# Two conditioned transformer layers, the second with an expert-choice feed-forward

A Trainium2 kernel in raw Bass, and a series of changes to it. Each change is traced through the code, then its result is given.

The kernel runs a FiLM-conditioned single-head layer on four sequences of 256 tokens, then a second layer with 16 heads and eight experts. Each engine has its own program, and counting semaphores are the only order between them. The 16 heads are taken as eight pairs by `run_pairs`, which gives the PE, ScalarE, VectorE and gpsimd the same sequence of slots: a prologue, a `Fori` loop over pairs and an epilogue. In a slot the PE makes scores, projections, transposes and value products in fixed PSUM banks. ScalarE takes exponentials and copies, VectorE takes maxima, sums and normalisation, and gpsimd normalises queries and keys in place in `qk_raw`.

## The inputs

The reference program's inputs, by name, type and shape:

~~~text
x: float32 [4, 256, 128]
cond_1024: float32 [4, 128]
L0_cond_norm1_w: float32 [128]
L0_cond_film1_w: float32 [128, 256]
L0_cond_film1_b: float32 [256]
L0_cond_q_w: float32 [128, 128]
L0_cond_q_b: float32 [128]
L0_cond_k_w: float32 [128, 128]
L0_cond_k_b: float32 [128]
L0_cond_v_w: float32 [128, 128]
L0_cond_v_b: float32 [128]
L0_cond_proj_w: float32 [128, 128]
L0_cond_proj_b: float32 [128]
L0_cond_norm2_w: float32 [128]
L0_cond_film2_w: float32 [128, 256]
L0_cond_film2_b: float32 [256]
L0_cond_mlp_w1: float32 [128, 512]
L0_cond_mlp_b1: float32 [512]
L0_cond_mlp_w2: float32 [512, 128]
L0_cond_mlp_b2: float32 [128]
L1_cond_W_ada: float32 [128, 128]
L1_cond_b_ada: float32 [128]
L1_cond_ln1_g: float32 [128]
L1_cond_ln1_b: float32 [128]
L1_cond_Wqkv: float32 [3072, 128]
L1_cond_qn_g: float32 [64]
L1_cond_qn_b: float32 [64]
L1_cond_kn_g: float32 [64]
L1_cond_kn_b: float32 [64]
L1_cond_Wout: float32 [128, 1024]
L1_cond_mlp_g: float32 [128]
L1_cond_mlp_b: float32 [128]
L1_cond_Wgate: float32 [8, 128]
L1_cond_fc1s: float32 [8, 512, 128]
L1_cond_b1s: float32 [8, 512]
L1_cond_fc2s: float32 [8, 128, 512]
L1_cond_b2s: float32 [8, 128]
~~~

## The kernel

This version passes the check below. Parts that the changes do not touch are left out, as marked.

~~~python
import concourse.bass as bass
from concourse import mybir
from contextlib import ExitStack
B, N, D = 4, 256, 128
TOK = B * N
P = 128
NT = TOK // P
TB = N // P
FF = 4 * D
FC = FF // P
H, HD = 16, 64
NP = H // 2
UP = 2 * B
E, DD = 8, 512
EC = DD // P
CAP = TOK // E
GR = P // E
VD = HD + 1
EPS0, EPS1 = 1e-6, 1e-5
SCALE0 = float(D) ** -0.5
COLS = {}
for _name, _n in (("norm1_w", 1), ("film1_b", 2), ("q_b", 1), ("k_b", 1), ("v_b", 1), ("norm2_w", 1),
                  ("film2_b", 2), ("mlp_b1", FC), ("b_ada", 1), ("ln1_g", 1), ("ln1_b", 1), ("qn_g", 1),
                  ("qn_b", 1), ("kn_g", 1), ("kn_b", 1), ("mlp_g", 1), ("mlp_b", 1), ("b1s", E * EC)):
    COLS[_name] = sum(n for _, n in COLS.values()), _n
NCOL = sum(n for _, n in COLS.values())
SHIFTS = [28] + list(range(24, -1, -4))
NR = len(SHIFTS)
CONST32 = {"ident": (0, P), "iota": (P, P), "step": (2 * P, NR)}
NCONST = 2 * P + NR
NORM_SLOTS = [(2 * b + 3, 1, b) for b in range(B)]
SUM_SLOTS = [(2 * b + 4, 1, b) for b in range(B - 1)] + [(2, 0, B - 1)]
TURN_SLOTS = [(2 * b + 5, 1, b) for b in range(B - 1)] + [(3, 0, B - 1)]
def in_range(p, dp):
    return not isinstance(p, int) or 0 <= p + dp < NP
def has_unit(p, s):
    return not isinstance(p, int) or 0 <= UP * p + s < UP * NP
def wait(eng, semaphore, value):
    if not isinstance(value, int) or value > 0:
        eng.wait_ge(semaphore, value)
def run_pairs(eng, slot_):
    for s in range(2, 2 + UP):
        slot_(-1, s)
    with eng.Fori(0, NP - 1) as p:
        for s in range(2, 2 + UP):
            slot_(p, s)
    for s in range(2, 2 + UP):
        slot_(NP - 1, s)
def conditioned_sequence_kernel(nc, x, cols, cond, film1_w, film2_w, wqkvp0, w_ada, mlp_w1, mlp_w2, rows,
                                wqkv, wout, wgate, fc1, fc2, b2s, const32, consti, constm, out):
    f32, bf16, f16, i32 = mybir.dt.float32, mybir.dt.bfloat16, mybir.dt.float16, mybir.dt.int32
    ALU, ACT, AX = mybir.AluOpType, mybir.ActivationFunctionType, mybir.AxisListType
    ds = bass.ds
    ctx = ExitStack()
    with ctx:
        def sb(name, shape, dt=f32):
            return ctx.enter_context(nc.sbuf_tensor(name, shape, dt))
        def sem(name):
            return ctx.enter_context(nc.semaphore(name))
        PS = ctx.enter_context(nc.psum_tensor("banks", [P, 8, 512], f32))
        cols_sb = sb("cols_sb", [P, NCOL])
        cond_sb = sb("cond_sb", [P, B])
        film_w = [sb("film1_sb", [P, 2 * D]), sb("film2_sb", [P, 2 * D])]
        w0 = sb("w0", [P, 4, D])
        wada_sb = sb("wada_sb", [P, D])
        w1_sb = sb("w1_sb", [P, FF])
        w2_sb = sb("w2_sb", [P, FC, D])
        rows_sb = sb("rows_sb", [P, 2, D])
        wqkv_sb = sb("wqkv_sb", [P, NP, 3, P])
        wout_sb = sb("wout_sb", [P, NP, D])
        wgate_sb = sb("wgate_sb", [P, E])
        fc1_sb = sb("fc1_sb", [P, E, DD])
        fc2_sb = sb("fc2_sb", [P, E, EC, D])
        b2_sb = sb("b2_sb", [P, E, D])
        c32 = sb("c32", [P, NCONST])
        ci = sb("ci", [P, NR + 1], i32)
        cm = sb("cm", [P, 3, P])
        identb = sb("identb", [P, P], bf16)
        iotab = sb("iotab", [P, P], bf16)
        blockb = sb("blockb", [P, P], bf16)
        ident = c32[:, 0:P]
        mhalf = sb("mhalf", [P, 2 * 4])
        def col(name, i=0):
            o = COLS[name][0] + i
            return cols_sb[:, o:o + 1]
        x0 = y_out = sb("x0_out", [P, NT, D])
        x2 = sb("x2", [P, NT, D])
        x3 = sb("x3", [P, NT, D])
        xn = [sb(f"xn{i}", [P, NT, D]) for i in range(2)]
        hT0 = sb("hT0", [P, TOK])
        hT = [hT0, hT0, sb("hT2", [P, TOK])]
        sq = sb("sq", [P, 2, D])
        ss = [sb("ss0", [P, NT]), sb("ss1", [P, NT])]
        rs = [sb(f"rs{i}", [P, NT]) for i in range(4)]
        var = [sb(f"var{i}", [P, NT]) for i in range(4)]
        stats = sb("stats", [P, 2, NT, 6])
        mv = sb("mv", [P, 2, NT, 2])
        silu = sb("silu", [P, 4, B])
        film1c = sb("film1c", [P, 2])
        fA = [sb("fA0", [P, B]), sb("fA1", [P, B])]
        fB = [sb(f"fB{i}", [P, B]) for i in range(3)]
        qbs = sb("qbs", [P, 1])
        nm0 = sb("nm0", [P, B, TB])
        reuse_a, reuse_b, reuse_c = sb("reuse_a", [P, NP * TOK]), sb("reuse_b", [P, FC * TOK]), \
            sb("reuse_c", [P, 6 * TOK])
        p0 = reuse_a[:, 0:2 * TOK].rearrange("p (b t m) -> p b t m", b=B, t=TB)
        sum0 = sb("sum0", [P, B, TB])
        rec0 = sb("rec0", [P, B, TB])
# ... lines 109 to 114 left out
        OH = reuse_b[:, :].bitcast(bf16).rearrange("p (t e c) -> p t e c", t=NT, e=E)
        def part(i):
            return reuse_c[:, i * TOK:(i + 1) * TOK]
        def rows_of(ap):
            return ap.rearrange("p (t d) -> p t d", d=D)
# ... lines 120 to 200 left out
        def tiles(t, b):
            return t[:, b * TB:(b + 1) * TB, :]
        block = ctx.enter_context(nc.Block())
        @block.sync
        def _(sp):
# ... lines 206 to 211 left out
            sp.dma_start(w2_sb[:, :, :], mlp_w2).then_inc(mlp_in, 16)
            sp.dma_start(wqkv_sb[:, :, :, :], wqkv).then_inc(qkvw_in, 16)
            sp.dma_start(wout_sb[:, :, :], wout).then_inc(out_in, 16)
            sp.dma_start(wgate_sb[:, :], wgate).then_inc(out_in, 16)
            sp.dma_start(ci[:, :], consti).then_inc(out_in, 16)
            sp.dma_start(cm[:, :, :], constm).then_inc(out_in, 16)
            sp.dma_start(b2_sb[:, :, :], b2s).then_inc(fc_in, 16)
            sp.dma_start(fc1_sb[:, :, :], fc1).then_inc(fc_in, 16)
            sp.dma_start(fc2_sb[:, :, :, :], fc2).then_inc(fc_in, 16)
            ov = out.rearrange("(t p) d -> p t d", p=P)
# ... lines 222 to 226 left out
        def _(pool):
            steps = [0]
            def rstd(dst, tmp, src, scale, eps, done):
                n = src.shape[1]
                nc.gpsimd.tensor_scalar(tmp, src, scale, eps, ALU.mult, ALU.add).then_inc(pool_step, 1)
                steps[0] += 1
                pool.wait_ge(pool_step, steps[0])
                nc.gpsimd.tensor_tensor(dst, tmp, mhalf[:, 0:n], ALU.pow).then_inc(done, 1)
            nc.gpsimd.memset(mhalf[:, :], -0.5).then_inc(mhalf_rdy, 1)
            nc.gpsimd.memset(vv[:, :, :, HD:VD], 1.0).then_inc(ones_rdy, 1)
            nc.gpsimd.memset(zero[:, :], 0.0).then_inc(ones_rdy, 1)
            pool.wait_ge(mhalf_rdy, 1)
            for b in range(B):
                pool.wait_ge(ss_rdy[0], b + 1)
                sl = slice(b * TB, (b + 1) * TB)
                rstd(rs[0][:, sl], var[0][:, sl], ss[0][:, sl], 1.0 / D, EPS0, rs_rdy[0])
            pool.wait_ge(l0_in, 32)
            for b in range(B):
                pool.wait_ge(x_in[b], 16)
                nc.gpsimd.tensor_tensor(tiles(xpb, b), tiles(x0, b),
                                        rows_sb[:, 0:1, :].broadcast_to([P, TB, D]), ALU.add).then_inc(xpb_rdy, 1)
            pool.wait_ge(wsum_rdy, 1)
            nc.gpsimd.tensor_tensor(wqkv_sb[:, :, 0:2, :].rearrange("p a g (h c) -> p a (g h) c", c=HD),
                                    wqkv_sb[:, :, 0:2, :].rearrange("p a g (h c) -> p a (g h) c", c=HD),
                                    wmean[:, :, :].unsqueeze(3).broadcast_to([P, NP, 4, HD]),
                                    ALU.add).then_inc(wc_rdy, 1)
            for b in range(B):
                sl = slice(b * TB, (b + 1) * TB)
                pool.wait_ge(ss_rdy[1], b + 1)
                rstd(rs[1][:, sl], var[1][:, sl], ss[1][:, sl], 1.0 / D, EPS0, rs_rdy[1])
                pool.wait_ge(x1_rdy, b + 1)
                nc.gpsimd.tensor_tensor(tiles(x1b, b), tiles(x1, b),
                                        rows_sb[:, 1:2, :].broadcast_to([P, TB, D]), ALU.add).then_inc(x1b_rdy, 1)
            for b in range(B):
                sl = slice(b * TB, (b + 1) * TB)
                pool.wait_ge(ss_rdy[2], b + 1)
                rstd(rs[2][:, sl], var[2][:, sl], mv[:, 0, sl, 1], 1.0, EPS1, rs_rdy[2])
            def slot_(p, s, late=True, early=True):
                for s0, dp, b in NORM_SLOTS:
                    if s != s0 or not in_range(p, dp):
                        continue
                    g = 4 * p + 4 * dp + b
                    pool.wait_ge(qkv_copied, 2 * g + 2)
                    raw = qk_raw[:, b * TB:(b + 1) * TB, :]
                    nc.gpsimd.tensor_tensor(qk_sq[:, :, :], raw, raw, ALU.mult).then_inc(sq_rdy, 1)
                    pool.wait_ge(var_rdy, g + 1)
                    nc.gpsimd.tensor_tensor(qk_rs[:, :], qk_var[:, :], mhalf[:, :], ALU.pow).then_inc(rs1_rdy, 1)
                    pool.wait_ge(rs1_rdy, g + 1)
                    nc.gpsimd.tensor_tensor(
                        raw.rearrange("p t (h c) -> p (t h) c", c=HD),
                        raw.rearrange("p t (h c) -> p (t h) c", c=HD),
                        qk_rs[:, :].unsqueeze(2).broadcast_to([P, 4 * TB, HD]), ALU.mult).then_inc(qkn_rdy, 1)
            run_pairs(pool, slot_)
            pool.wait_ge(ss_rdy[3], 1)
            rstd(rs[3][:, :], var[3][:, :], mv[:, 1, :, 1], 1.0, EPS1, rs_rdy[3])
            pool.wait_ge(xn3_rdy, 1)
            nc.gpsimd.tensor_copy(xh[:, 0, :, :], xn[1][:, :, :]).then_inc(xh_rdy, 1)
            pool.wait_ge(xh_rdy, 1)
            nc.gpsimd.tensor_tensor(xh[:, 1, :, :], xn[1][:, :, :], xh[:, 0, :, :],
                                    ALU.subtract).then_inc(xh_rdy, 1)
        def experts_pe(pe, mm, tr):
            pe.wait_ge(out_in, 64)
            pe.wait_ge(ot_rdy, 4 * NP)
            for t in range(NT):
                for a in range(NP):
# ... lines 292 to 339 left out
            for e in range(E + 2):
# ... lines 341 to 366 left out
                if e >= 2:
# ... lines 368 to 370 left out
                    for t in range(NT):
                        for j in range(3):
                            last = mm(PS[:, 6 + t // 4, (t % 4) * D:(t % 4 + 1) * D],
                                      ohT[:, f % 2, t * P:(t + 1) * P], y3[:, f % 2, j, :],
                                      start=(f == 0 and t % 4 == 0 and j == 0), stop=(f == E - 1 and j == 2),
                                      skip_group_check=True)
                    last.then_inc(sc_mm, 1)
        @block.tensor
        def _(pe):
            mm, tr = nc.tensor.matmul, nc.tensor.transpose
            pe.wait_ge(film_in, 64)
            for i in range(2):
                for j in range(2):
                    o = 4 * (2 * i + j)
                    last = mm(PS[:, 7, o:o + B], film_w[i][:, j * D:(j + 1) * D], cond_sb[:, :],
                              start=True, stop=True)
            last.then_inc(film_mm, 1)
            pe.wait_ge(const_in, 32)
            def transposes(i, src, bank):
                for b in range(B):
                    pe.wait_ge(xn_rdy[i], b + 1)
                    for t in range(TB):
                        last = tr(PS[:, bank(b), t * P:(t + 1) * P], src[:, b * TB + t, :], ident)
                    last.then_inc(t_done[i], 1)
            transposes(0, xn[0], lambda b: b)
            pe.wait_ge(silu_rdy, 1)
            pe.wait_ge(film_rdy, 1)
            mm(PS[:, 7, 0:B], wada_sb[:, :], silu[:, 3, :], start=True, stop=True).then_inc(ada_mm, 1)
            pe.wait_ge(l0_in, 32)
            for b in range(B):
                pe.wait_ge(h_rdy[0], b + 1)
                if b == B - 1:
                    pe.wait_ge(film_rdy, 2)
                h = hT[0][:, b * N:(b + 1) * N]
                mm(PS[:, 4 + b, 0:N], w0[:, 0, :], h, start=True, stop=True)
                mm(PS[:, 4 + b, N:2 * N], w0[:, 1, :], h, start=True, stop=True)
# ... lines 407 to 438 left out
            for b in range(B):
                pe.wait_ge(h_rdy[1], b + 1)
                for c in range(FC):
                    last = mm(PS[:, b + 4 * (c // 2), (c % 2) * N:(c % 2 + 1) * N], w1_sb[:, c * P:(c + 1) * P],
                              hT[1][:, b * N:(b + 1) * N], start=True, stop=True)
                    if c % 2:
                        last.then_inc(up_mm, 1)
            for b in range(B):
                pe.wait_ge(gel_rdy, b + 1)
                for t in range(TB):
                    for c in range(FC):
                        last = mm(PS[:, b, t * P:(t + 1) * P],
                                  gel[:, c, b * N + t * P:b * N + (t + 1) * P], w2_sb[:, c, :],
                                  start=(c == 0), stop=(c == FC - 1))
                last.then_inc(down_mm, 1)
            transposes(2, xn[0], lambda b: 4 + b)
            pe.wait_ge(wc_rdy, 1)
            pe.wait_ge(qkvw_in, 16)
            pe.wait_ge(h_rdy[2], B)
            def scores(p, s, b, hh):
                u = UP * p + s
                pe.wait_ge(qk_rdy, 4 * (p + s // UP) + b + 1)
                wait(pe, exp_rdy, u - 1)
                hs = slice(hh * HD, (hh + 1) * HD)
                for t in range(TB):
                    last = mm(PS[:, s % 2, t * N:(t + 1) * N], qT[hs, b, t * P:(t + 1) * P], kT[hs, b, :],
                              start=True, stop=True)
                last.then_inc(s_mm, 1)
            def make_qkv(p, t):
                g = 8 * p + t
                wait(pe, qkv_copied, g)
                h = hT[2][:, t * P:(t + 1) * P]
                pp = slice(p, p + 1) if isinstance(p, int) else ds(p, 1)
                mm(PS[:, 4, 0:2 * P], h, wqkv_sb[:, pp, 0:2, :], start=True, stop=True)
                mm(PS[:, 4, 2 * P:3 * P], h, wqkv_sb[:, pp, 2, :], start=True, stop=True).then_inc(qkv_mm, 1)
            def turn_probs(p, s):
                u = UP * p + s
                pe.wait_ge(exp_rdy, u + 1)
                wait(pe, pt_rdy, u - 1)
                for m in range(TB):
                    for t in range(TB):
                        last = tr(PS[:, 2 + s % 2, m * N + t * P:m * N + (t + 1) * P],
                                  pr[:, s % 2, t, m * P:(m + 1) * P], ident)
                last.then_inc(pt_mm, 1)
            def turn_qk(p, b):
                g = 4 * p + b
                pe.wait_ge(qkn_rdy, g + 1)
                wait(pe, qk_rdy, g)
                for i in range(2):
                    for t in range(TB):
                        last = tr(PS[:, 5, i * N + t * P:i * N + (t + 1) * P], qk_raw[:, b * TB + t, i * P:(i + 1) * P],
                                  ident)
                last.then_inc(qkt_mm, 1)
            def values(p, s):
                u, b, hh = UP * p + s, (s % UP) // 2, s % 2
                pe.wait_ge(pt_rdy, u + 1)
                wait(pe, o_rdy, u)
                for t in range(TB):
                    for m in range(TB):
                        last = mm(PS[:, 6, t * VD:(t + 1) * VD], pT[:, s % 2, m, t * P:(t + 1) * P],
                                  vv[:, b * TB + m, hh, :], start=(m == 0), stop=(m == TB - 1))
                last.then_inc(pv_mm, 1)
            def turn_out(p, b):
                g = 4 * p + b
                pe.wait_ge(o_rdy, 2 * g + 2)
                if isinstance(p, int):
                    wait(pe, ot_rdy, g)
                for t in range(TB):
                    last = tr(PS[:, 7, t * P:(t + 1) * P], on[:, b * TB + t, :], ident)
                last.then_inc(ot_mm, 1)
            pe.wait_ge(ones_rdy, 2)
            def slot_(p, s):
                if has_unit(p, s + 1):
                    scores(p, s + 1, (s + 1) % UP // 2, (s + 1) % 2)
                if has_unit(p, s - 1):
                    values(p, s - 1)
                if in_range(p, 1):
                    make_qkv(p + 1, s - 2)
                if has_unit(p, s):
                    turn_probs(p, s)
                for s0, dp, b in TURN_SLOTS:
                    if s == s0 and in_range(p, dp):
                        turn_qk(p + dp, b)
                if s in (3, 5, 7, 9) and in_range(p, 0):
                    turn_out(p, (s - 3) // 2)
            run_pairs(pe, slot_)
            experts_pe(pe, mm, tr)
        @block.scalar
        def _(act):
            av = nc.scalar.activation
            act.dma_start(cols_sb[:, :], cols).then_inc(film_in, 16)
            act.dma_start(cond_sb[:, :], cond).then_inc(film_in, 16)
            act.dma_start(film_w[0][:, :], film1_w).then_inc(film_in, 16)
            act.dma_start(film_w[1][:, :], film2_w).then_inc(film_in, 16)
            act.dma_start(c32[:, :], const32).then_inc(const_in, 16)
            act.dma_start(wada_sb[:, :], w_ada).then_inc(const_in, 16)
            act.wait_ge(film_in, 64)
            av(silu[:, 0, :], cond_sb[:, :], ACT.Exp, scale=-1.0).then_inc(silu_exp, 1)
            def turned(i, bank, scale, bias):
                for b in range(B):
                    act.wait_ge(t_done[i], b + 1)
                    av(hT[i][:, b * N:(b + 1) * N], PS[:, bank(b), 0:N], ACT.Identity, scale=scale(b),
                       bias=bias(b)).then_inc(h_rdy[i], 1)
            act.wait_ge(film_rdy, 1)
            turned(0, lambda b: b, lambda b: fA[0][:, b:b + 1], lambda b: fB[0][:, b:b + 1])
            for b in range(B):
                act.wait_ge(qkv0_mm, b + 1)
                av(qT0[:, b * N:(b + 1) * N], PS[:, 4 + b, 0:N], ACT.Identity, scale=SCALE0, bias=qbs[:, :])
                av(kT0[:, b * N:(b + 1) * N], PS[:, 4 + b, N:2 * N], ACT.Identity,
                   bias=col("k_b")).then_inc(qk0_rdy, 1)
            for b in range(B):
                act.wait_ge(nm0_rdy, b + 1)
                for t in range(TB):
                    last = av(p0[:, b, t, :], PS[:, 4 + b, t * N:(t + 1) * N], ACT.Exp, bias=nm0[:, b, t:t + 1],
                              accum_out=sum0[:, b, t:t + 1])
                last.then_inc(exp0_rdy, 1)
            for b in range(B):
                act.wait_ge(o0_mm, b + 1)
                av(oT0[:, b * N:(b + 1) * N], PS[:, 4 + b, 0:N], ACT.Identity, bias=col("v_b")).then_inc(o0_rdy, 1)
            turned(1, lambda b: 4 + b, lambda b: fA[1][:, b:b + 1], lambda b: fB[1][:, b:b + 1])
            for b in range(B):
                for c in range(FC):
                    if c % 2 == 0:
                        act.wait_ge(up_mm, 2 * b + c // 2 + 1)
                    last = av(gel[:, c, b * N:(b + 1) * N], PS[:, b + 4 * (c // 2), (c % 2) * N:(c % 2 + 1) * N],
                              ACT.Gelu, bias=col("mlp_b1", c))
                last.then_inc(gel_rdy, 1)
            act.wait_ge(film_rdy, 3)
            turned(2, lambda b: 4 + b, lambda b: col("ln1_g"), lambda b: fB[2][:, b:b + 1])
            def copy_qkv(p, t):
                g = 8 * p + t
                act.wait_ge(qkv_mm, g + 1)
                av(qk_raw[:, t, :], PS[:, 4, 0:2 * P], ACT.Copy)
                av(vv[:, t, :, 0:HD], PS[:, 4, 2 * P:3 * P].rearrange("p (h c) -> p h c", c=HD),
                   ACT.Copy).then_inc(qkv_copied, 1)
            def exps(p, s):
                u = UP * p + s
                act.wait_ge(nm_rdy, u + 1)
                wait(act, pt_mm, u - 1)
                for t in range(TB):
                    last = av(pr[:, s % 2, t, :], PS[:, s % 2, t * N:(t + 1) * N], ACT.Exp,
                              bias=nm[:, s % 2, t:t + 1])
                last.then_inc(exp_rdy, 1)
            def norm_qk(p, b):
                g = 4 * p + b
                act.wait_ge(qkt_mm, g + 1)
                av(qT[:, b, :], PS[:, 5, 0:N], ACT.Identity, scale=qg8[:, 0:1], bias=qg8[:, 1:2])
                av(kT[:, b, :], PS[:, 5, N:2 * N], ACT.Identity, scale=col("kn_g"),
                   bias=col("kn_b")).then_inc(qk_rdy, 1)
            def copy_out(p, b):
                g = 4 * p + b
                act.wait_ge(ot_mm, g + 1)
                pp = slice(p, p + 1) if isinstance(p, int) else ds(p, 1)
                av(oT[:, pp, b * N:(b + 1) * N], PS[:, 7, 0:N], ACT.Copy).then_inc(ot_rdy, 1)
            def slot_(p, s):
                if has_unit(p, s + 1):
                    exps(p, s + 1)
                if in_range(p, 1):
                    copy_qkv(p + 1, s - 2)
                for s0, dp, b in TURN_SLOTS:
                    if s == s0 and in_range(p, dp):
                        norm_qk(p + dp, b)
                if s in (3, 5, 7, 9) and in_range(p, 0):
                    copy_out(p, (s - 3) // 2)
            act.wait_ge(ones_rdy, 2)
            run_pairs(act, slot_)
            for i in range(2):
                act.wait_ge(x3t_mm, i + 1)
                av(x3T[:, 512 * i:512 * (i + 1)], PS[:, 2 + i, :], ACT.Copy).then_inc(x3t_rdy, 1)
            act.wait_ge(lsub_rdy, 1)
            av(lexp[:, :, :], lsub[:, :, :], ACT.Exp).then_inc(lexp_rdy, 1)
            for i in range(2):
                act.wait_ge(gt_mm, i + 1)
                av(V[:, 512 * i:512 * (i + 1)], PS[:, 5 + i, :], ACT.Copy).then_inc(v_rdy, 1)
            act.wait_ge(nmr_rdy, 1)
            for t in range(NT):
                last = av(xn[1][:, t, :], x3[:, t, :], ACT.Identity, scale=rs[3][:, t:t + 1], bias=nmr[:, t:t + 1])
            last.then_inc(xn3_rdy, 1)
            for i in range(2):
                act.wait_ge(gath_mm, i + 1)
                av(gT[:, 4 * i:4 * i + 4, :], PS[:, i, :].rearrange("p (e c) -> p e c", c=CAP), ACT.Identity,
                   scale=col("mlp_g"), bias=col("mlp_b")).then_inc(g_rdy, 1)
            for e in range(E):
                act.wait_ge(fc1_mm, e + 1)
                if e >= 2:
                    act.wait_ge(fc2_mm, e - 1)
                for c in range(EC):
                    last = av(hid[:, e % 2, c, :], PS[:, e % 2, c * CAP:(c + 1) * CAP], ACT.Gelu_apprx_tanh,
# ... lines 627 to 629 left out
        def _(dve):
# ... lines 631 to 633 left out
            def link(ins):
                ins.then_inc(dve_step, 1)
                steps[0] += 1
                dve.wait_ge(dve_step, steps[0])
            def squares(i, src, b):
                for t in range(TB):
                    n = b * TB + t
                    if n >= 2 or i:
                        dve.wait_ge(dve_step, steps[0])
                    last = nc.vector.tensor_tensor_reduce(out=sq[:, t, :], in0=src[:, n, :], in1=src[:, n, :],
                                                          scale=1.0, scalar=0.0, op0=ALU.mult, op1=ALU.add,
                                                          accum_out=ss[i][:, n:n + 1])
                last.then_inc(ss_rdy[i], 1)
            def scaled(i, src, dst, b):
                dve.wait_ge(rs_rdy[i], b + 1)
                for t in range(TB):
                    n = b * TB + t
                    last = ts(dst[:, n, :], src[:, n, :], rs[i][:, n:n + 1], None, ALU.mult)
                last.then_inc(xn_rdy[i], 1)
# ... lines 653 to 659 left out
            link(nc.vector.reciprocal(silu[:, 2, :], silu[:, 1, :]))
            tt(silu[:, 3, :], cond_sb[:, :], silu[:, 2, :], ALU.mult).then_inc(silu_rdy, 1)
            ts(film1c[:, 0:1], col("film1_b", 0), 1.0, None, ALU.add)
            ts(film1c[:, 1:2], col("film2_b", 0), 1.0, None, ALU.add)
# ... lines 664 to 672 left out
            dve.wait_ge(ada_mm, 1)
            ts(fB[2][:, :], PS[:, 7, 0:B], col("b_ada"), col("ln1_b"), ALU.add, ALU.add).then_inc(film_rdy, 1)
            for b in range(B):
                dve.wait_ge(qkv0_mm, b + 1)
# ... lines 677 to 691 left out
            link(red(wsum[:, :, :], wqkv_sb[:, :, 0:2, :].rearrange("p a g (h c) -> p a (g h) c", c=HD), AX.X,
                     ALU.add))
            ts(wmean[:, :, :], wsum[:, :, :], -1.0 / HD, None, ALU.mult).then_inc(wsum_rdy, 1)
            for b in range(B):
                dve.wait_ge(proj_mm, b + 1)
                dve.wait_ge(xpb_rdy, b + 1)
                tt(tiles(x1, b), PS[:, b, 0:N].rearrange("p (t d) -> p t d", d=D), tiles(xpb, b),
                   ALU.add).then_inc(x1_rdy, 1)
                dve.wait_ge(x1_rdy, b + 1)
                if b:
# ... lines 702 to 707 left out
            ts(qg8[:, 0:1], col("qn_g"), HD ** -0.5, None, ALU.mult)
            ts(qg8[:, 1:2], col("qn_b"), HD ** -0.5, None, ALU.mult).then_inc(film_rdy, 1)
            def row_stats(i, src, n):
                link(nc.vector.bn_stats(stats[:, i, n, :], src[:, n, :]))
                return nc.vector.bn_aggr(mv[:, i, n, :], stats[:, i, n, :])
            for b in range(B):
                dve.wait_ge(down_mm, b + 1)
                dve.wait_ge(x1b_rdy, b + 1)
                tt(tiles(x2, b), PS[:, b, 0:N].rearrange("p (t d) -> p t d", d=D), tiles(x1b, b),
                   ALU.add).then_inc(x2_rdy, 1)
                dve.wait_ge(x2_rdy, b + 1)
                for t in range(TB):
                    last = row_stats(0, x2, b * TB + t)
                last.then_inc(ss_rdy[2], 1)
            for b in range(B):
                dve.wait_ge(rs_rdy[2], b + 1)
                dve.wait_ge(t_done[0], b + 1)
                for t in range(TB):
                    n = b * TB + t
                    last = ts(xn[0][:, n, :], x2[:, n, :], mv[:, 0, n, 0:1], rs[2][:, n:n + 1], ALU.subtract,
                              ALU.mult)
                last.then_inc(xn_rdy[2], 1)
            def row_max(p, s):
                u = UP * p + s
                dve.wait_ge(s_mm, u + 1)
                wait(dve, exp_rdy, u - 1)
                red(nm[:, s % 2, :], PS[:, s % 2, :].rearrange("p (t m) -> p t m", m=N), AX.X, ALU.max,
                    negate=True).then_inc(nm_rdy, 1)
            def copy_probs(p, s):
                u = UP * p + s
                dve.wait_ge(pt_mm, u + 1)
                wait(dve, pv_mm, u - 1)
                cp(pT[:, s % 2, :, :], PS[:, 2 + s % 2, :].rearrange("p (m n) -> p m n", n=N)).then_inc(pt_rdy, 1)
            def sum_squares(p, b):
                g = 4 * p + b
                dve.wait_ge(sq_rdy, g + 1)
                red(qk_ss[:, :], qk_sq[:, :, :].rearrange("p t (h c) -> p (t h) c", c=HD), AX.X,
                    ALU.add).then_inc(qkss_rdy, 1)
                dve.wait_ge(qkss_rdy, g + 1)
                wait(dve, rs1_rdy, g)
                ts(qk_var[:, :], qk_ss[:, :], 1.0 / HD, EPS1, ALU.mult, ALU.add).then_inc(var_rdy, 1)
            def normalize(p, s):
                u, b, hh = UP * p + s, (s % UP) // 2, s % 2
                dve.wait_ge(pv_mm, u + 1)
                o = PS[:, 6, 0:TB * VD].rearrange("p (t c) -> p t c", c=VD)
                nc.vector.reciprocal(rec[:, s % 2, :], o[:, :, HD]).then_inc(rec_rdy, 1)
                dve.wait_ge(rec_rdy, u + 1)
                tt(on[:, b * TB:(b + 1) * TB, hh * HD:(hh + 1) * HD], o[:, :, 0:HD],
                   rec[:, s % 2, :].unsqueeze(2).broadcast_to([P, TB, HD]), ALU.mult).then_inc(o_rdy, 1)
            def slot_(p, s):
                if has_unit(p, s + 1):
                    row_max(p, s + 1)
                for s0, dp, b in SUM_SLOTS:
                    if s == s0 and in_range(p, dp):
                        sum_squares(p + dp, b)
                if has_unit(p, s):
                    copy_probs(p, s)
                if has_unit(p, s - 1):
                    normalize(p, s - 1)
            run_pairs(dve, slot_)
            for i in range(2):
                dve.wait_ge(wo_mm, i + 1)
                tt(x3[:, 4 * i:4 * i + 4, :], PS[:, i, :].rearrange("p (t d) -> p t d", d=D),
                   x2[:, 4 * i:4 * i + 4, :], ALU.add).then_inc(x3_rdy, 1)
                dve.wait_ge(x3_rdy, i + 1)
                for t in range(4):
# ... lines 774 to 798 left out
            dve.wait_ge(rs_rdy[3], 1)
            stt(nmr[:, :], mv[:, 1, :, 0], -1.0, rs[3][:, :], ALU.mult, ALU.mult).then_inc(nmr_rdy, 1)
            dve.wait_ge(gt_mm, 3)
            link(cp(V2[:, :], PS[:, 7, 0:P]))
# ... lines 803 to 805 left out
            with dve.Fori(0, NR) as r:
# ... lines 807 to 809 left out
                dve.wait_ge(cnt_rdy, r + 1)
                ts(okb[:, :], cnt[:, 0:1], float(CAP), None, ALU.is_ge).then_inc(ok_rdy, 1)
                dve.wait_ge(k_mm, r + 1)
                ts(digit[:, :], PS[:, 4, 0:1], -1.0, c32[:, ds(r + 2 * P, 1)], ALU.add, ALU.mult)\
# ... lines 814 to 820 left out
            link(ts(gt[:, :], V2[:, :], kth, None, ALU.is_gt, ALU.add, accum_out=cnt[:, 1:2]))
            ts(eq[:, :], V2[:, :], kth, None, ALU.is_equal, ALU.add, accum_out=cnt[:, 2:3]).then_inc(tie_rdy, 1)
            dve.wait_ge(tie_rdy, 1)
            nc.vector.tensor_tensor_scan(scan1[:, :], eq[:, :], zero[:, :], 0.0, ALU.add, ALU.add)
            dve.wait_ge(tie_mm, 1)
            link(ts(need[:, :], PS[:, 5, 0:1], -1.0, float(CAP), ALU.mult, ALU.add))
            link(stt(sel[:, :], scan1[:, :], need[:, :], eq[:, :], ALU.is_le, ALU.mult))
            stt(mask[:, :], gt[:, :], 0.0, sel[:, :], ALU.add, ALU.add, accum_out=cnt[:, 3:4]).then_inc(off_rdy, 1)
            dve.wait_ge(off_rdy, 1)
            link(nc.vector.tensor_tensor_scan(scan2[:, :], mask[:, :], zero[:, :], 0.0, ALU.add, ALU.add))
            dve.wait_ge(off_mm, 1)
            stt(slot[:, :], scan2[:, :], PS[:, 6, 0:1], mask[:, :], ALU.add, ALU.mult).then_inc(slot_rdy, 1)
            dve.wait_ge(slot_mm, 1)
            link(cp(slotT[:, :, :, :], PS[:, 7, 0:P].rearrange("p (e t j) -> p e t j", t=NT, j=2)))
# ... lines 835 to 839 left out
            dve.wait_ge(w_mm, 1)
            red(wsel[:, :], PS[:, 4, 0:3 * E].rearrange("p (e j) -> p e j", j=3), AX.X, ALU.add).then_inc(w_rdy, 1)
            dve.wait_ge(w_rdy, 1)
            dve.wait_ge(fc_in, 48)
            for e in range(E + 1):
# ... lines 845 to 849 left out
                if e >= 1:
# ... lines 851 to 855 left out
                    if f >= 2:
                        dve.wait_ge(sc_mm, f - 1)
                    tt(y, PS[:, 4 + f % 2, 0:D], b2_sb[:, f, :], ALU.add).then_inc(ysum_rdy, 1)
                    dve.wait_ge(ysum_rdy, f + 1)
                    link(ts(z, y, wsel[:, f:f + 1], None, ALU.mult))
# ... lines 861 to 866 left out
            for i in range(2):
                tt(y_out[:, 4 * i:4 * i + 4, :], PS[:, 6 + i, :].rearrange("p (t d) -> p t d", d=D),
                   x3[:, 4 * i:4 * i + 4, :], ALU.add).then_inc(out_rdy, 1)
def kernel(**inputs):
    import numpy as np
# ... lines 872 to 878 left out
    for n in ("qn_g", "qn_b", "kn_g", "kn_b"):
        columns[n] = np.tile(g1(n), 2)
# ... lines 881 to 903 left out
    args = [nc.dram_tensor(k, v.shape, mybir.dt.from_np(v.dtype), kind="ExternalInput").ap()
            for k, v in arrays.items()]
    args.append(nc.dram_tensor("out_0", (TOK, D), mybir.dt.float32, kind="ExternalOutput").ap())
# ... lines 907 to 910 left out
~~~

## The check

Each version is built for the chip and then run in the instruction-level simulator with its race detector on. The run must end, and the outputs must be finite and agree with the reference within bounds. A version can fail by a data race (a PSUM bank conflict among them), a semaphore race, a deadlock, NaN or inf, wrong values, a read of memory that it has not written, or a refusal by the build. The simulator fills memory that was never written with NaN and refuses most reads of bytes that still belong to an earlier tile.

## Change 1, to the kernel above

~~~diff
--- before.py
+++ after.py
@@ -28,9 +28,6 @@
 NR = len(SHIFTS)
 CONST32 = {"ident": (0, P), "iota": (P, P), "step": (2 * P, NR)}
 NCONST = 2 * P + NR
-NORM_SLOTS = [(2 * b + 3, 1, b) for b in range(B)]
-SUM_SLOTS = [(2 * b + 4, 1, b) for b in range(B - 1)] + [(2, 0, B - 1)]
-TURN_SLOTS = [(2 * b + 5, 1, b) for b in range(B - 1)] + [(3, 0, B - 1)]
 def in_range(p, dp):
     return not isinstance(p, int) or 0 <= p + dp < NP
 def has_unit(p, s):
@@ -39,7 +36,7 @@
     if not isinstance(value, int) or value > 0:
         eng.wait_ge(semaphore, value)
 def run_pairs(eng, slot_):
-    for s in range(2, 2 + UP):
+    for s in range(3, 2 + UP):
         slot_(-1, s)
     with eng.Fori(0, NP - 1) as p:
         for s in range(2, 2 + UP):
@@ -262,7 +259,7 @@
                 pool.wait_ge(ss_rdy[2], b + 1)
                 rstd(rs[2][:, sl], var[2][:, sl], mv[:, 0, sl, 1], 1.0, EPS1, rs_rdy[2])
             def slot_(p, s, late=True, early=True):
-                for s0, dp, b in NORM_SLOTS:
+                for s0, dp, b in ((2, 0, 3), (4, 1, 0), (6, 1, 1), (8, 1, 2)):
                     if s != s0 or not in_range(p, dp):
                         continue
                     g = 4 * p + 4 * dp + b
@@ -385,7 +382,7 @@
                     last = mm(PS[:, 7, o:o + B], film_w[i][:, j * D:(j + 1) * D], cond_sb[:, :],
                               start=True, stop=True)
             last.then_inc(film_mm, 1)
-            pe.wait_ge(const_in, 32)
+            pe.wait_ge(const_in, 16)
             def transposes(i, src, bank):
                 for b in range(B):
                     pe.wait_ge(xn_rdy[i], b + 1)
@@ -501,8 +498,7 @@
             def turn_out(p, b):
                 g = 4 * p + b
                 pe.wait_ge(o_rdy, 2 * g + 2)
-                if isinstance(p, int):
-                    wait(pe, ot_rdy, g)
+                wait(pe, ot_rdy, g)
                 for t in range(TB):
                     last = tr(PS[:, 7, t * P:(t + 1) * P], on[:, b * TB + t, :], ident)
                 last.then_inc(ot_mm, 1)
@@ -510,15 +506,17 @@
             def slot_(p, s):
                 if has_unit(p, s + 1):
                     scores(p, s + 1, (s + 1) % UP // 2, (s + 1) % 2)
+                if s >= 3 and in_range(p, 1):
+                    make_qkv(p + 1, s - 3)
+                if s == 2 and in_range(p, 0):
+                    make_qkv(p, UP - 1)
+                if has_unit(p, s):
+                    turn_probs(p, s)
+                for s0, dp, b in ((2, 0, 2), (4, 0, 3), (6, 1, 0), (8, 1, 1)):
+                    if s == s0 and in_range(p, dp):
+                        turn_qk(p + dp, b)
                 if has_unit(p, s - 1):
                     values(p, s - 1)
-                if in_range(p, 1):
-                    make_qkv(p + 1, s - 2)
-                if has_unit(p, s):
-                    turn_probs(p, s)
-                for s0, dp, b in TURN_SLOTS:
-                    if s == s0 and in_range(p, dp):
-                        turn_qk(p + dp, b)
                 if s in (3, 5, 7, 9) and in_range(p, 0):
                     turn_out(p, (s - 3) // 2)
             run_pairs(pe, slot_)
@@ -591,11 +589,13 @@
                 pp = slice(p, p + 1) if isinstance(p, int) else ds(p, 1)
                 av(oT[:, pp, b * N:(b + 1) * N], PS[:, 7, 0:N], ACT.Copy).then_inc(ot_rdy, 1)
             def slot_(p, s):
+                if s >= 3 and in_range(p, 1):
+                    copy_qkv(p + 1, s - 3)
+                if s == 2 and in_range(p, 0):
+                    copy_qkv(p, UP - 1)
                 if has_unit(p, s + 1):
                     exps(p, s + 1)
-                if in_range(p, 1):
-                    copy_qkv(p + 1, s - 2)
-                for s0, dp, b in TURN_SLOTS:
+                for s0, dp, b in ((2, 0, 2), (4, 0, 3), (6, 1, 0), (8, 1, 1)):
                     if s == s0 and in_range(p, dp):
                         norm_qk(p + dp, b)
                 if s in (3, 5, 7, 9) and in_range(p, 0):
@@ -750,6 +750,7 @@
                 u, b, hh = UP * p + s, (s % UP) // 2, s % 2
                 dve.wait_ge(pv_mm, u + 1)
                 o = PS[:, 6, 0:TB * VD].rearrange("p (t c) -> p t c", c=VD)
+                wait(dve, o_rdy, u - 1)
                 nc.vector.reciprocal(rec[:, s % 2, :], o[:, :, HD]).then_inc(rec_rdy, 1)
                 dve.wait_ge(rec_rdy, u + 1)
                 tt(on[:, b * TB:(b + 1) * TB, hh * HD:(hh + 1) * HD], o[:, :, 0:HD],
@@ -757,7 +758,7 @@
             def slot_(p, s):
                 if has_unit(p, s + 1):
                     row_max(p, s + 1)
-                for s0, dp, b in SUM_SLOTS:
+                for s0, dp, b in ((3, 0, 3), (5, 1, 0), (7, 1, 1), (9, 1, 2)):
                     if s == s0 and in_range(p, dp):
                         sum_squares(p + dp, b)
                 if has_unit(p, s):
~~~

The change moves the query, key and value work of `make_qkv` and `copy_qkv` one slot later, reorders the attention slots around it, and lowers the tensor engine's wait on `const_in` to 16. Two things are to be checked: whether `copy_qkv` overwrites `vv` and `qk_raw` only after the previous pair's reads, and whether the `const_in` wait ensures that `c32` has landed before `transposes` reads `ident`.

In slot s of pair p the PE runs `make_qkv(p + 1, s - 3)`, so the next pair's tiles of batch b start in slot 2b+3. Pair p's last read of that batch of `vv` is `values(p, s - 1)` in slot 2b+2. Its read of `qk_raw` is `turn_qk`: slots 6 and 8 of pair p-1 for b = 0 and 1, slots 2 and 4 of pair p for b = 2 and 3. `turn_qk` waits on `qkn_rdy`, so gpsimd has finished too. The Trainium skill's TensorE page says matmuls complete in program order, so `act.wait_ge(qkv_mm, g + 1)` covers all these reads.

ScalarE issues `c32` and then `wada_sb`, each with `.then_inc(const_in, 16)`. Both span 128 partitions, so each adds its 16 as one increment from each of 16 DMA engines. Eight engines done with both transfers give 16 while eight others still carry `c32`. `pe.wait_ge(const_in, 16)` then passes, and `transposes` reads `ident`, a slice of `c32`, that has not fully landed. The wait does not identify which transfer met it.

Verdict: it fails with a semaphore race.

Result: the version failed with a semaphore race.

~~~text
SemaphoreRace: PE (I-245) waits for semaphore $110 const_in >= 16, which can be met by Activation (I-1490) (incremented it to 16) and also by Activation (I-1491) (incremented it to 32): on hardware the wait may pass after either.
~~~

## Change 2, to the kernel above

~~~diff
--- before.py
+++ after.py
@@ -28,9 +28,6 @@
 NR = len(SHIFTS)
 CONST32 = {"ident": (0, P), "iota": (P, P), "step": (2 * P, NR)}
 NCONST = 2 * P + NR
-NORM_SLOTS = [(2 * b + 3, 1, b) for b in range(B)]
-SUM_SLOTS = [(2 * b + 4, 1, b) for b in range(B - 1)] + [(2, 0, B - 1)]
-TURN_SLOTS = [(2 * b + 5, 1, b) for b in range(B - 1)] + [(3, 0, B - 1)]
 def in_range(p, dp):
     return not isinstance(p, int) or 0 <= p + dp < NP
 def has_unit(p, s):
@@ -39,7 +36,7 @@
     if not isinstance(value, int) or value > 0:
         eng.wait_ge(semaphore, value)
 def run_pairs(eng, slot_):
-    for s in range(2, 2 + UP):
+    for s in range(3, 2 + UP):
         slot_(-1, s)
     with eng.Fori(0, NP - 1) as p:
         for s in range(2, 2 + UP):
@@ -262,13 +259,17 @@
                 pool.wait_ge(ss_rdy[2], b + 1)
                 rstd(rs[2][:, sl], var[2][:, sl], mv[:, 0, sl, 1], 1.0, EPS1, rs_rdy[2])
             def slot_(p, s, late=True, early=True):
-                for s0, dp, b in NORM_SLOTS:
+                for s0, dp, b in ((2, 0, 3), (4, 1, 0), (6, 1, 1), (8, 1, 2)):
                     if s != s0 or not in_range(p, dp):
                         continue
                     g = 4 * p + 4 * dp + b
                     pool.wait_ge(qkv_copied, 2 * g + 2)
+                    wait(pool, qkss_rdy, g)
                     raw = qk_raw[:, b * TB:(b + 1) * TB, :]
                     nc.gpsimd.tensor_tensor(qk_sq[:, :, :], raw, raw, ALU.mult).then_inc(sq_rdy, 1)
+                    pool.wait_ge(qkss_rdy, g + 1)
+                    nc.gpsimd.tensor_scalar(qk_var[:, :], qk_ss[:, :], 1.0 / HD, EPS1, ALU.mult,
+                                            ALU.add).then_inc(var_rdy, 1)
                     pool.wait_ge(var_rdy, g + 1)
                     nc.gpsimd.tensor_tensor(qk_rs[:, :], qk_var[:, :], mhalf[:, :], ALU.pow).then_inc(rs1_rdy, 1)
                     pool.wait_ge(rs1_rdy, g + 1)
@@ -385,7 +386,7 @@
                     last = mm(PS[:, 7, o:o + B], film_w[i][:, j * D:(j + 1) * D], cond_sb[:, :],
                               start=True, stop=True)
             last.then_inc(film_mm, 1)
-            pe.wait_ge(const_in, 32)
+            pe.wait_ge(const_in, 16)
             def transposes(i, src, bank):
                 for b in range(B):
                     pe.wait_ge(xn_rdy[i], b + 1)
@@ -457,7 +458,7 @@
             pe.wait_ge(h_rdy[2], B)
             def scores(p, s, b, hh):
                 u = UP * p + s
-                pe.wait_ge(qk_rdy, 4 * (p + s // UP) + b + 1)
+                pe.wait_ge(qk_rdy, 4 * ((UP * p + s - s % UP) // UP if isinstance(p, int) else p + s // UP) + b + 1)
                 wait(pe, exp_rdy, u - 1)
                 hs = slice(hh * HD, (hh + 1) * HD)
                 for t in range(TB):
@@ -501,8 +502,7 @@
             def turn_out(p, b):
                 g = 4 * p + b
                 pe.wait_ge(o_rdy, 2 * g + 2)
-                if isinstance(p, int):
-                    wait(pe, ot_rdy, g)
+                wait(pe, ot_rdy, g)
                 for t in range(TB):
                     last = tr(PS[:, 7, t * P:(t + 1) * P], on[:, b * TB + t, :], ident)
                 last.then_inc(ot_mm, 1)
@@ -510,15 +510,17 @@
             def slot_(p, s):
                 if has_unit(p, s + 1):
                     scores(p, s + 1, (s + 1) % UP // 2, (s + 1) % 2)
+                if s >= 3 and in_range(p, 1):
+                    make_qkv(p + 1, s - 3)
+                if s == 2 and in_range(p, 0):
+                    make_qkv(p, UP - 1)
+                if has_unit(p, s):
+                    turn_probs(p, s)
+                for s0, dp, b in ((2, 0, 2), (4, 0, 3), (6, 1, 0), (8, 1, 1)):
+                    if s == s0 and in_range(p, dp):
+                        turn_qk(p + dp, b)
                 if has_unit(p, s - 1):
                     values(p, s - 1)
-                if in_range(p, 1):
-                    make_qkv(p + 1, s - 2)
-                if has_unit(p, s):
-                    turn_probs(p, s)
-                for s0, dp, b in TURN_SLOTS:
-                    if s == s0 and in_range(p, dp):
-                        turn_qk(p + dp, b)
                 if s in (3, 5, 7, 9) and in_range(p, 0):
                     turn_out(p, (s - 3) // 2)
             run_pairs(pe, slot_)
@@ -591,11 +593,13 @@
                 pp = slice(p, p + 1) if isinstance(p, int) else ds(p, 1)
                 av(oT[:, pp, b * N:(b + 1) * N], PS[:, 7, 0:N], ACT.Copy).then_inc(ot_rdy, 1)
             def slot_(p, s):
+                if s >= 3 and in_range(p, 1):
+                    copy_qkv(p + 1, s - 3)
+                if s == 2 and in_range(p, 0):
+                    copy_qkv(p, UP - 1)
                 if has_unit(p, s + 1):
                     exps(p, s + 1)
-                if in_range(p, 1):
-                    copy_qkv(p + 1, s - 2)
-                for s0, dp, b in TURN_SLOTS:
+                for s0, dp, b in ((2, 0, 2), (4, 0, 3), (6, 1, 0), (8, 1, 1)):
                     if s == s0 and in_range(p, dp):
                         norm_qk(p + dp, b)
                 if s in (3, 5, 7, 9) and in_range(p, 0):
@@ -741,15 +745,14 @@
             def sum_squares(p, b):
                 g = 4 * p + b
                 dve.wait_ge(sq_rdy, g + 1)
+                wait(dve, var_rdy, g)
                 red(qk_ss[:, :], qk_sq[:, :, :].rearrange("p t (h c) -> p (t h) c", c=HD), AX.X,
                     ALU.add).then_inc(qkss_rdy, 1)
-                dve.wait_ge(qkss_rdy, g + 1)
-                wait(dve, rs1_rdy, g)
-                ts(qk_var[:, :], qk_ss[:, :], 1.0 / HD, EPS1, ALU.mult, ALU.add).then_inc(var_rdy, 1)
             def normalize(p, s):
                 u, b, hh = UP * p + s, (s % UP) // 2, s % 2
                 dve.wait_ge(pv_mm, u + 1)
                 o = PS[:, 6, 0:TB * VD].rearrange("p (t c) -> p t c", c=VD)
+                wait(dve, o_rdy, u - 1)
                 nc.vector.reciprocal(rec[:, s % 2, :], o[:, :, HD]).then_inc(rec_rdy, 1)
                 dve.wait_ge(rec_rdy, u + 1)
                 tt(on[:, b * TB:(b + 1) * TB, hh * HD:(hh + 1) * HD], o[:, :, 0:HD],
@@ -757,7 +760,7 @@
             def slot_(p, s):
                 if has_unit(p, s + 1):
                     row_max(p, s + 1)
-                for s0, dp, b in SUM_SLOTS:
+                for s0, dp, b in ((3, 0, 3), (5, 1, 0), (7, 1, 1), (9, 1, 2)):
                     if s == s0 and in_range(p, dp):
                         sum_squares(p + dp, b)
                 if has_unit(p, s):
~~~

The change reschedules the attention slots, moves the computation of `qk_var` from the vector engine to gpsimd, rewrites the `qk_rdy` count in `scores`, and waits for 16 on `const_in`. Two things are to be checked: whether `c32` and `wada_sb` have landed before the tensor engine reads them, and whether `qkss_rdy` and `var_rdy` order every write and read of `qk_ss` and `qk_var`.

`c32` and `wada_sb` are loaded back to back from ScalarE's queue, and each adds 16 to `const_in`, 32 in all. The Trainium skill's DMA page says that the engines of one transfer finish independently, each adding 1, and that with two transfers on one semaphore the later one's early completions can fill the count. Ten increments from `c32` and six from `wada_sb` make 16 with six shares of `c32` outstanding. `pe.wait_ge(const_in, 16)` can pass there, before `transposes` reads `ident`. When the PE reaches `mm(PS[:, 7, 0:B], wada_sb[:, :], silu[:, 3, :]`, it has still asked `const_in` for only 16 of 32. The wait is ambiguous between the two transfers, and neither read is ordered by it.

For group g, `red` writes `qk_ss` after `wait(dve, var_rdy, g)`, so gpsimd has finished reading group g-1. gpsimd writes `qk_var` after `qkss_rdy` reaches g+1, adds the only `var_rdy` increment of the group, and waits for `rs1_rdy` at g+1 before the next group. That place holds; the failure is the `const_in` wait.

Verdict: it fails with a semaphore race.

Result: the version failed with a semaphore race.

~~~text
SemaphoreRace: PE (I-268) waits for semaphore $110 const_in >= 16, which can be met by Activation (I-1513) (incremented it to 16) and also by Activation (I-1514) (incremented it to 32): on hardware the wait may pass after either.
~~~

## Change 3, to the kernel above

~~~diff
--- before.py
+++ after.py
@@ -28,9 +28,6 @@
 NR = len(SHIFTS)
 CONST32 = {"ident": (0, P), "iota": (P, P), "step": (2 * P, NR)}
 NCONST = 2 * P + NR
-NORM_SLOTS = [(2 * b + 3, 1, b) for b in range(B)]
-SUM_SLOTS = [(2 * b + 4, 1, b) for b in range(B - 1)] + [(2, 0, B - 1)]
-TURN_SLOTS = [(2 * b + 5, 1, b) for b in range(B - 1)] + [(3, 0, B - 1)]
 def in_range(p, dp):
     return not isinstance(p, int) or 0 <= p + dp < NP
 def has_unit(p, s):
@@ -39,7 +36,7 @@
     if not isinstance(value, int) or value > 0:
         eng.wait_ge(semaphore, value)
 def run_pairs(eng, slot_):
-    for s in range(2, 2 + UP):
+    for s in range(3, 2 + UP):
         slot_(-1, s)
     with eng.Fori(0, NP - 1) as p:
         for s in range(2, 2 + UP):
@@ -66,10 +63,12 @@
         w1_sb = sb("w1_sb", [P, FF])
         w2_sb = sb("w2_sb", [P, FC, D])
         rows_sb = sb("rows_sb", [P, 2, D])
-        wqkv_sb = sb("wqkv_sb", [P, NP, 3, P])
         wout_sb = sb("wout_sb", [P, NP, D])
         wgate_sb = sb("wgate_sb", [P, E])
         fc1_sb = sb("fc1_sb", [P, E, DD])
+        wqkv_sb = fc1_sb[:, :, :].rearrange("p e c -> p (e c)")[:, 0:NP * 3 * P].rearrange(
+            "p (a g c) -> p a g c", a=NP, g=3)
+        wqkv16 = sb("wqkv16", [P, 2, NP, 3 * P], f16)
         fc2_sb = sb("fc2_sb", [P, E, EC, D])
         b2_sb = sb("b2_sb", [P, E, D])
         c32 = sb("c32", [P, NCONST])
@@ -88,7 +87,8 @@
         x3 = sb("x3", [P, NT, D])
         xn = [sb(f"xn{i}", [P, NT, D]) for i in range(2)]
         hT0 = sb("hT0", [P, TOK])
-        hT = [hT0, hT0, sb("hT2", [P, TOK])]
+        hT = [hT0, hT0, hT0]
+        h16 = sb("h16", [P, 2, TOK], f16)
         sq = sb("sq", [P, 2, D])
         ss = [sb("ss0", [P, NT]), sb("ss1", [P, NT])]
         rs = [sb(f"rs{i}", [P, NT]) for i in range(4)]
@@ -262,7 +262,7 @@
                 pool.wait_ge(ss_rdy[2], b + 1)
                 rstd(rs[2][:, sl], var[2][:, sl], mv[:, 0, sl, 1], 1.0, EPS1, rs_rdy[2])
             def slot_(p, s, late=True, early=True):
-                for s0, dp, b in NORM_SLOTS:
+                for s0, dp, b in ((2, 0, 3), (4, 1, 0), (6, 1, 1), (8, 1, 2)):
                     if s != s0 or not in_range(p, dp):
                         continue
                     g = 4 * p + 4 * dp + b
@@ -501,8 +501,7 @@
             def turn_out(p, b):
                 g = 4 * p + b
                 pe.wait_ge(o_rdy, 2 * g + 2)
-                if isinstance(p, int):
-                    wait(pe, ot_rdy, g)
+                wait(pe, ot_rdy, g)
                 for t in range(TB):
                     last = tr(PS[:, 7, t * P:(t + 1) * P], on[:, b * TB + t, :], ident)
                 last.then_inc(ot_mm, 1)
@@ -510,15 +509,17 @@
             def slot_(p, s):
                 if has_unit(p, s + 1):
                     scores(p, s + 1, (s + 1) % UP // 2, (s + 1) % 2)
+                if s >= 3 and in_range(p, 1):
+                    make_qkv(p + 1, s - 3)
+                if s == 2 and in_range(p, 0):
+                    make_qkv(p, UP - 1)
+                if has_unit(p, s):
+                    turn_probs(p, s)
+                for s0, dp, b in ((2, 0, 2), (4, 0, 3), (6, 1, 0), (8, 1, 1)):
+                    if s == s0 and in_range(p, dp):
+                        turn_qk(p + dp, b)
                 if has_unit(p, s - 1):
                     values(p, s - 1)
-                if in_range(p, 1):
-                    make_qkv(p + 1, s - 2)
-                if has_unit(p, s):
-                    turn_probs(p, s)
-                for s0, dp, b in TURN_SLOTS:
-                    if s == s0 and in_range(p, dp):
-                        turn_qk(p + dp, b)
                 if s in (3, 5, 7, 9) and in_range(p, 0):
                     turn_out(p, (s - 3) // 2)
             run_pairs(pe, slot_)
@@ -591,11 +592,13 @@
                 pp = slice(p, p + 1) if isinstance(p, int) else ds(p, 1)
                 av(oT[:, pp, b * N:(b + 1) * N], PS[:, 7, 0:N], ACT.Copy).then_inc(ot_rdy, 1)
             def slot_(p, s):
+                if s >= 3 and in_range(p, 1):
+                    copy_qkv(p + 1, s - 3)
+                if s == 2 and in_range(p, 0):
+                    copy_qkv(p, UP - 1)
                 if has_unit(p, s + 1):
                     exps(p, s + 1)
-                if in_range(p, 1):
-                    copy_qkv(p + 1, s - 2)
-                for s0, dp, b in TURN_SLOTS:
+                for s0, dp, b in ((2, 0, 2), (4, 0, 3), (6, 1, 0), (8, 1, 1)):
                     if s == s0 and in_range(p, dp):
                         norm_qk(p + dp, b)
                 if s in (3, 5, 7, 9) and in_range(p, 0):
@@ -750,6 +753,7 @@
                 u, b, hh = UP * p + s, (s % UP) // 2, s % 2
                 dve.wait_ge(pv_mm, u + 1)
                 o = PS[:, 6, 0:TB * VD].rearrange("p (t c) -> p t c", c=VD)
+                wait(dve, o_rdy, u - 1)
                 nc.vector.reciprocal(rec[:, s % 2, :], o[:, :, HD]).then_inc(rec_rdy, 1)
                 dve.wait_ge(rec_rdy, u + 1)
                 tt(on[:, b * TB:(b + 1) * TB, hh * HD:(hh + 1) * HD], o[:, :, 0:HD],
@@ -757,7 +761,7 @@
             def slot_(p, s):
                 if has_unit(p, s + 1):
                     row_max(p, s + 1)
-                for s0, dp, b in SUM_SLOTS:
+                for s0, dp, b in ((3, 0, 3), (5, 1, 0), (7, 1, 1), (9, 1, 2)):
                     if s == s0 and in_range(p, dp):
                         sum_squares(p + dp, b)
                 if has_unit(p, s):
~~~

The change reschedules the attention slots, makes `wqkv_sb` a view of `fc1_sb`, lets all entries of `hT` share `hT0`, and allocates `wqkv16` and `h16`. Two things are to be checked: whether the third `turned` pass writes `hT0` only after the MLP matmuls have read it, and whether the load of `fc1_sb` lands only after the last read of `wqkv_sb`.

The third `turned` pass writes `hT0` after `act.wait_ge(t_done[i], b + 1)` with i = 2. The PE issues all 16 up-projection matmuls that read `hT[1]`, then the down projection, then `transposes(2, ...)`, which posts `t_done[2]`. The Trainium skill's TensorE page says matmuls complete in program order. ScalarE has also waited for `up_mm` up to 8 in its `ACT.Gelu` loop. The reads of `hT0` are finished, so this place holds.

`wqkv_sb` is now the first 8·3·128 = 3072 of the 4096 floats in each partition of `fc1_sb`. The sync engine issues the `wqkv` load with `.then_inc(qkvw_in, 16)`, then `wout`, `wgate`, `ci`, `cm` and `b2`, then the `fc1` load over all 4096. No wait stands between these lines, and a shared queue does not order two transfers' writes. Both write the same 3072 floats, and either may land last.

The `fc1` load is also unordered against `make_qkv`, which reads `wqkv_sb` through all eight pairs. The two loads collide first, before any matmul reads the weights.

Verdict: it fails with a data race.

Result: the version failed with a data race.

~~~text
RaceCondition: Single-core race (core 0)
WRITE(fc1_sb) without proper synchronization with prior op WRITE(fc1_sb) that updates qkvw_in to 16, but this WRITE only waited on qkvw_in >= 0. Both are SDMA packets (numbered per (queue, engine) ring, over the whole run, in the order their producers registered them): prior is packets on HWDGE queue of SP (qSPDynamicHW) engines 0,1,2,3,4,5,6,7,8,9,10,11,12,13,14,15 (#8 on engine 0); current is packets on HWDGE queue of SP (qSPDynamicHW) engines 0,1,2,3,4,5,6,7,8,9,10,11,12,13,14,15 (#14 on engine 0): same ring (engine 0), but no packet from #8 up to (not including) #14 carries DMB or WB, and  [cut]
[cut]
~~~

## Change 4, to the kernel above

~~~diff
--- before.py
+++ after.py
@@ -28,9 +28,6 @@
 NR = len(SHIFTS)
 CONST32 = {"ident": (0, P), "iota": (P, P), "step": (2 * P, NR)}
 NCONST = 2 * P + NR
-NORM_SLOTS = [(2 * b + 3, 1, b) for b in range(B)]
-SUM_SLOTS = [(2 * b + 4, 1, b) for b in range(B - 1)] + [(2, 0, B - 1)]
-TURN_SLOTS = [(2 * b + 5, 1, b) for b in range(B - 1)] + [(3, 0, B - 1)]
 def in_range(p, dp):
     return not isinstance(p, int) or 0 <= p + dp < NP
 def has_unit(p, s):
@@ -39,7 +36,7 @@
     if not isinstance(value, int) or value > 0:
         eng.wait_ge(semaphore, value)
 def run_pairs(eng, slot_):
-    for s in range(2, 2 + UP):
+    for s in range(3, 2 + UP):
         slot_(-1, s)
     with eng.Fori(0, NP - 1) as p:
         for s in range(2, 2 + UP):
@@ -262,7 +259,7 @@
                 pool.wait_ge(ss_rdy[2], b + 1)
                 rstd(rs[2][:, sl], var[2][:, sl], mv[:, 0, sl, 1], 1.0, EPS1, rs_rdy[2])
             def slot_(p, s, late=True, early=True):
-                for s0, dp, b in NORM_SLOTS:
+                for s0, dp, b in ((2, 0, 3), (4, 1, 0), (6, 1, 1), (8, 1, 2)):
                     if s != s0 or not in_range(p, dp):
                         continue
                     g = 4 * p + 4 * dp + b
@@ -501,8 +498,7 @@
             def turn_out(p, b):
                 g = 4 * p + b
                 pe.wait_ge(o_rdy, 2 * g + 2)
-                if isinstance(p, int):
-                    wait(pe, ot_rdy, g)
+                wait(pe, ot_rdy, g)
                 for t in range(TB):
                     last = tr(PS[:, 7, t * P:(t + 1) * P], on[:, b * TB + t, :], ident)
                 last.then_inc(ot_mm, 1)
@@ -510,15 +506,17 @@
             def slot_(p, s):
                 if has_unit(p, s + 1):
                     scores(p, s + 1, (s + 1) % UP // 2, (s + 1) % 2)
+                if s >= 3 and in_range(p, 1):
+                    make_qkv(p + 1, s - 3)
+                if s == 2 and in_range(p, 0):
+                    make_qkv(p, UP - 1)
+                if has_unit(p, s):
+                    turn_probs(p, s)
+                for s0, dp, b in ((2, 0, 2), (4, 0, 3), (6, 1, 0), (8, 1, 1)):
+                    if s == s0 and in_range(p, dp):
+                        turn_qk(p + dp, b)
                 if has_unit(p, s - 1):
                     values(p, s - 1)
-                if in_range(p, 1):
-                    make_qkv(p + 1, s - 2)
-                if has_unit(p, s):
-                    turn_probs(p, s)
-                for s0, dp, b in TURN_SLOTS:
-                    if s == s0 and in_range(p, dp):
-                        turn_qk(p + dp, b)
                 if s in (3, 5, 7, 9) and in_range(p, 0):
                     turn_out(p, (s - 3) // 2)
             run_pairs(pe, slot_)
@@ -568,6 +566,8 @@
             def copy_qkv(p, t):
                 g = 8 * p + t
                 act.wait_ge(qkv_mm, g + 1)
+                wait(act, qkt_mm, 4 * p + t // 2 - 3)
+                wait(act, pv_mm, 8 * p + 2 * (t // 2) - 6)
                 av(qk_raw[:, t, :], PS[:, 4, 0:2 * P], ACT.Copy)
                 av(vv[:, t, :, 0:HD], PS[:, 4, 2 * P:3 * P].rearrange("p (h c) -> p h c", c=HD),
                    ACT.Copy).then_inc(qkv_copied, 1)
@@ -591,11 +591,13 @@
                 pp = slice(p, p + 1) if isinstance(p, int) else ds(p, 1)
                 av(oT[:, pp, b * N:(b + 1) * N], PS[:, 7, 0:N], ACT.Copy).then_inc(ot_rdy, 1)
             def slot_(p, s):
+                if s >= 3 and in_range(p, 1):
+                    copy_qkv(p + 1, s - 3)
+                if s == 2 and in_range(p, 0):
+                    copy_qkv(p, UP - 1)
                 if has_unit(p, s + 1):
                     exps(p, s + 1)
-                if in_range(p, 1):
-                    copy_qkv(p + 1, s - 2)
-                for s0, dp, b in TURN_SLOTS:
+                for s0, dp, b in ((2, 0, 2), (4, 0, 3), (6, 1, 0), (8, 1, 1)):
                     if s == s0 and in_range(p, dp):
                         norm_qk(p + dp, b)
                 if s in (3, 5, 7, 9) and in_range(p, 0):
@@ -750,6 +752,7 @@
                 u, b, hh = UP * p + s, (s % UP) // 2, s % 2
                 dve.wait_ge(pv_mm, u + 1)
                 o = PS[:, 6, 0:TB * VD].rearrange("p (t c) -> p t c", c=VD)
+                wait(dve, o_rdy, u - 1)
                 nc.vector.reciprocal(rec[:, s % 2, :], o[:, :, HD]).then_inc(rec_rdy, 1)
                 dve.wait_ge(rec_rdy, u + 1)
                 tt(on[:, b * TB:(b + 1) * TB, hh * HD:(hh + 1) * HD], o[:, :, 0:HD],
@@ -757,7 +760,7 @@
             def slot_(p, s):
                 if has_unit(p, s + 1):
                     row_max(p, s + 1)
-                for s0, dp, b in SUM_SLOTS:
+                for s0, dp, b in ((3, 0, 3), (5, 1, 0), (7, 1, 1), (9, 1, 2)):
                     if s == s0 and in_range(p, dp):
                         sum_squares(p + dp, b)
                 if has_unit(p, s):
~~~

The change moves `make_qkv` and `copy_qkv` one slot later, reorders the attention slots, and adds waits on `qkt_mm` and `pv_mm` in `copy_qkv` and on `o_rdy` in `normalize`. Two things are to be checked: whether the counts awaited in `copy_qkv` cover the previous pair's reads of `qk_raw` and `vv`, and whether every wait in the new slot order can be met without a cycle between engines.

`copy_qkv` for pair q and batch b = t // 2 awaits `qkt_mm` at 4q+b-3, which is 4(q-1)+b+1: the increment of `turn_qk(q-1, b)`. That transpose waited on `qkn_rdy`, so gpsimd's work on the batch is finished as well. It awaits `pv_mm` at 8q+2b-6, which is 8(q-1)+2b+2: both units 2b and 2b+1 of pair q-1 have read `vv`. For q = 0 the values are at most 0, and there is no earlier pair. The counts match the reads exactly.

In slot s the PE waits only on earlier slots: `exp_rdy` for unit s, `pt_rdy` for unit s-1, `qkv_copied` for the previous tile, `qkn_rdy` for a gpsimd group begun two slots back, and `qk_rdy`, `o_rdy` and `ot_rdy` counts posted in earlier slots. VectorE waits on this slot's PE work and on squares from the slot before. ScalarE waits on this slot's PE work and on VectorE's maximum of this slot; its two new counts were posted by `values` in slot 2b+2 and by earlier `turn_qk`, ahead of `make_qkv` in slot 2b+3. gpsimd waits on this slot's copies, then on the next slot's sum. `wait(dve, o_rdy, u - 1)` asks for VectorE's own unit u-2. gpsimd's wait on the next slot's sum is the one wait that points forward: the sum needs the PE's scores of its own slot, and the PE asks for that group's `qkn_rdy` one slot later, so no circle closes.

Verdict: it passes the check.

Result: the version passed the check.
